# Reordering the side work at the first layer-1 attention step: output projection, FFN output and FFN hidden pieces around `attention8`

A Trainium2 kernel in Tile, reviewed for correctness before it was run.

## The reference

~~~python
import numpy as np
import jax
import jax.numpy as jnp
def _softmax(x, axis=-1):
    return jax.nn.softmax(x, axis=axis)
def _gelu(x):
    return jax.nn.gelu(x, approximate=True)
def _silu(x):
    return jax.nn.silu(x)
def _sigmoid(x):
    return jax.nn.sigmoid(x)
def _layernorm(x, axis=-1, eps=1e-05):
    m = jnp.mean(x, axis=axis, keepdims=True)
    v = jnp.var(x, axis=axis, keepdims=True)
    return (x - m) / jnp.sqrt(v + eps)
def _scatter_add(tgt, idx, src, axis=0):
    return tgt.at[idx].add(src)
def _segment_sum(src, seg, n):
    return jax.ops.segment_sum(src, seg, n)
kernel_name = 'mk_flamingo_gated_d2_seqx_r2_a54e1a'
def setup_inputs(seed: int=0):
    np.random.seed(seed)
    _w = jnp.asarray
    def _rec_inputs():
        import jax
        import jax.numpy as jnp
        _rk = jax.random.key(seed)
        x = -0.0002928 + 1 * jax.random.normal(jax.random.fold_in(_rk, 1), (8, 224, 512), jnp.float32)
        _lenS = 224 - jax.random.randint(jax.random.fold_in(_rk, 7), (8,), 0, max(1, 224 // 4) + 1, jnp.int32)
        _lenS2 = 750 - jax.random.randint(jax.random.fold_in(_rk, 8), (8,), 0, max(1, 750 // 4) + 1, jnp.int32)
        _ctx_1024P = jax.random.normal(jax.random.fold_in(_rk, 11), (8, 16, 512), jnp.float32)
        _ctx_1024c = jax.random.dirichlet(jax.random.fold_in(_rk, 511), 0.3 * jnp.ones((16,), jnp.float32), (8, 750))
        _ctx_1024t = jnp.einsum('bsk,bkd->bsd', _ctx_1024c, _ctx_1024P)
        _ctx_1024t = _ctx_1024t * jax.lax.rsqrt(jnp.mean(jnp.square(_ctx_1024t)) + 1e-12) * 0.953939
        ctx_1024 = -1.39393e-06 + 0.999914 * (_ctx_1024t + 0.3 * jax.random.normal(jax.random.fold_in(_rk, 611), (8, 750, 512), jnp.float32))
        _validS = jnp.arange(224)[None, :] < _lenS[:, None]
        _validS2 = jnp.arange(750)[None, :] < _lenS2[:, None]
        _causal = jnp.tril(jnp.ones((224, 224), dtype=bool))
        mask_BxSxS2_bf1 = jnp.ones((8, 224, 750), dtype=bool)
        _g = jax.random.normal(jax.random.fold_in(_rk, 9001), (2, 2), jnp.float32)
        _g = jnp.sign(_g) * jnp.maximum(jnp.abs(_g), 1.0) + (_g == 0) * 1.0
        g_xattn = _g[0]
        g_ffn = _g[1]
        return (x, ctx_1024, mask_BxSxS2_bf1, g_xattn, g_ffn)
    x, ctx_1024, mask_BxSxS2_bf1, g_xattn, g_ffn = _rec_inputs()
    def _L0_xattn_setup():
        import jax, jax.numpy as jnp
        import numpy as np
        EMBED_DIM = 512
        NUM_HEADS = 16
        DIM_K = EMBED_DIM // NUM_HEADS
        B, S = (2, 1024)
        key = jax.random.key(seed)
        ks = jax.random.split(key, 7)
        scale = 1.0 / np.sqrt(EMBED_DIM)
        return {'query': jax.random.normal(ks[0], (B, S, EMBED_DIM), dtype=jnp.float32), 'key': jax.random.normal(ks[1], (B, S, EMBED_DIM), dtype=jnp.float32), 'value': jax.random.normal(ks[2], (B, S, EMBED_DIM), dtype=jnp.float32), 'Wq': jax.random.normal(ks[3], (EMBED_DIM, EMBED_DIM), dtype=jnp.float32) * scale, 'Wk': jax.random.normal(ks[4], (EMBED_DIM, EMBED_DIM), dtype=jnp.float32) * scale, 'Wv': jax.random.normal(ks[5], (EMBED_DIM, EMBED_DIM), dtype=jnp.float32) * scale, 'Wo': jax.random.normal(ks[6], (EMBED_DIM, EMBED_DIM), dtype=jnp.float32) * scale}
    _L0_xattn_all = _L0_xattn_setup()
    _L0_xattn_in = {k: v for k, v in _L0_xattn_all.items() if k in ('Wq', 'Wk', 'Wv', 'Wo')}
    del _L0_xattn_all
    def _L0_ffn_setup():
        import jax, jax.numpy as jnp
        import numpy as np
        B, S, D_MODEL, D_HIDDEN = (4, 1024, 512, 2048)
        def act_quant(x):
            scale = 127.0 / jnp.clip(jnp.max(jnp.abs(x), axis=-1, keepdims=True), 1e-05)
            return jnp.clip(jnp.round(x * scale), -128, 127) / scale
        def weight_quant(w):
            scale = 1.0 / jnp.clip(jnp.mean(jnp.abs(w)), 1e-05)
            return jnp.clip(jnp.round(w * scale), -1, 1) / scale
        def bit_linear(x, w):
            xq = x + jax.lax.stop_gradient(act_quant(x) - x)
            wq = w + jax.lax.stop_gradient(weight_quant(w) - w)
            return jnp.einsum('bsd,hd->bsh', xq, wq)
        def depthwise_conv1d(x_bcl, w, b):
            y = jax.lax.conv_general_dilated(x_bcl, w, window_strides=(1,), padding=[(1, 1)], dimension_numbers=('NCH', 'OIH', 'NCH'), feature_group_count=x_bcl.shape[1])
            return y + b[None, :, None]
        key = jax.random.key(seed)
        ks = jax.random.split(key, 5)
        lim1 = 1.0 / np.sqrt(D_MODEL)
        lim2 = 1.0 / np.sqrt(D_HIDDEN)
        limc = 1.0 / np.sqrt(3.0)
        return {'x': jax.random.normal(ks[0], (B, S, D_MODEL), dtype=jnp.float32), 'w1': jax.random.uniform(ks[1], (D_HIDDEN, D_MODEL), jnp.float32, -lim1, lim1), 'conv_w': jax.random.uniform(ks[2], (D_HIDDEN, 1, 3), jnp.float32, -limc, limc), 'conv_b': jax.random.uniform(ks[3], (D_HIDDEN,), jnp.float32, -limc, limc), 'w2': jax.random.uniform(ks[4], (D_MODEL, D_HIDDEN), jnp.float32, -lim2, lim2)}
    _L0_ffn_all = _L0_ffn_setup()
    _L0_ffn_in = {k: v for k, v in _L0_ffn_all.items() if k in ('w1', 'conv_w', 'conv_b', 'w2')}
    del _L0_ffn_all
    def _L1_xattn_setup():
        import jax, jax.numpy as jnp
        import numpy as np
        DIM = 512
        HEAD_DIM = 64
        NUM_HEADS = DIM // HEAD_DIM
        SCALE = HEAD_DIM ** (-0.5)
        key = jax.random.key(seed)
        k_x, k_ctx, k_wq, k_wkv, k_wo = jax.random.split(key, 5)
        B, N, M = (2, 1024, 1024)
        x = jax.random.normal(k_x, (B, N, DIM), dtype=jnp.float32)
        context = jax.random.normal(k_ctx, (B, M, DIM), dtype=jnp.float32)
        mask = jnp.ones((B, N, M), dtype=bool)
        s = DIM ** (-0.5)
        Wq = jax.random.normal(k_wq, (DIM, DIM), dtype=jnp.float32) * s
        Wkv = jax.random.normal(k_wkv, (DIM, 2 * DIM), dtype=jnp.float32) * s
        Wo = jax.random.normal(k_wo, (DIM, DIM), dtype=jnp.float32) * s
        return {'x': x, 'context': context, 'mask': mask, 'Wq': Wq, 'Wkv': Wkv, 'Wo': Wo}
    _L1_xattn_all = _L1_xattn_setup()
    _L1_xattn_in = {k: v for k, v in _L1_xattn_all.items() if k in ('Wq', 'Wkv', 'Wo')}
    del _L1_xattn_all
    def _L1_ffn_setup():
        import jax, jax.numpy as jnp
        import numpy as np
        BLOCK = 16
        _GRID = jnp.array([0.0, 0.5, 1.0, 1.5, 2.0, 3.0, 4.0, 6.0], dtype=jnp.float32)
        _MID = jnp.array([0.25, 0.75, 1.25, 1.75, 2.5, 3.5, 5.0], dtype=jnp.float32)
        def fp4_quant_dequant(x):
            shape = x.shape
            xb = x.reshape(shape[:-1] + (shape[-1] // BLOCK, BLOCK))
            scale = jnp.max(jnp.abs(xb), axis=-1, keepdims=True) / 6.0
            scale = jnp.maximum(scale, jnp.float32(1e-12))
            xn = xb / scale
            idx = jnp.searchsorted(_MID, jnp.abs(xn))
            q = _GRID[idx] * jnp.sign(xn) * scale
            return q.reshape(shape)
        def fp4_linear(x, w):
            xq = fp4_quant_dequant(x)
            wq = fp4_quant_dequant(w)
            return jnp.einsum('bsk,nk->bsn', xq, wq)
        key = jax.random.key(seed)
        k1, k2, k3, k4 = jax.random.split(key, 4)
        H, I = (512, 1408)
        x = jax.random.normal(k1, (4, 2048, H), dtype=jnp.float32)
        w_gate = jax.random.normal(k2, (I, H), dtype=jnp.float32) * 0.02
        w_up = jax.random.normal(k3, (I, H), dtype=jnp.float32) * 0.02
        w_down = jax.random.normal(k4, (H, I), dtype=jnp.float32) * 0.02
        return {'x': x, 'w_gate': w_gate, 'w_up': w_up, 'w_down': w_down}
    _L1_ffn_all = _L1_ffn_setup()
    _L1_ffn_in = {k: v for k, v in _L1_ffn_all.items() if k in ('w_gate', 'w_up', 'w_down')}
    del _L1_ffn_all
    return {'x': x, 'ctx_1024': ctx_1024, 'mask_BxSxS2_bf1': mask_BxSxS2_bf1, 'g_xattn': g_xattn, 'g_ffn': g_ffn, 'L0_xattn_Wq': _L0_xattn_in['Wq'], 'L0_xattn_Wk': _L0_xattn_in['Wk'], 'L0_xattn_Wv': _L0_xattn_in['Wv'], 'L0_xattn_Wo': _L0_xattn_in['Wo'], 'L0_ffn_w1': _L0_ffn_in['w1'], 'L0_ffn_conv_w': _L0_ffn_in['conv_w'], 'L0_ffn_conv_b': _L0_ffn_in['conv_b'], 'L0_ffn_w2': _L0_ffn_in['w2'], 'L1_xattn_Wq': _L1_xattn_in['Wq'], 'L1_xattn_Wkv': _L1_xattn_in['Wkv'], 'L1_xattn_Wo': _L1_xattn_in['Wo'], 'L1_ffn_w_gate': _L1_ffn_in['w_gate'], 'L1_ffn_w_up': _L1_ffn_in['w_up'], 'L1_ffn_w_down': _L1_ffn_in['w_down']}
def reference(x, ctx_1024, mask_BxSxS2_bf1, g_xattn, g_ffn, L0_xattn_Wq, L0_xattn_Wk, L0_xattn_Wv, L0_xattn_Wo, L0_ffn_w1, L0_ffn_conv_w, L0_ffn_conv_b, L0_ffn_w2, L1_xattn_Wq, L1_xattn_Wkv, L1_xattn_Wo, L1_ffn_w_gate, L1_ffn_w_up, L1_ffn_w_down):
    import jax
    import jax.numpy as jnp
    def _L0_xattn_ref(query, key, value, Wq, Wk, Wv, Wo):
        import jax, jax.numpy as jnp
        import numpy as np
        EMBED_DIM = 512
        NUM_HEADS = 16
        DIM_K = EMBED_DIM // NUM_HEADS
        B, S = (2, 1024)
        b, s, e = query.shape
        def proj(x, W):
            y = x @ W.T
            return y.reshape(b, -1, NUM_HEADS, DIM_K).transpose(0, 2, 1, 3)
        q = proj(query, Wq)
        k = proj(key, Wk)
        v = proj(value, Wv)
        scores = jnp.einsum('bhqd,bhkd->bhqk', q, k) / jnp.sqrt(jnp.float32(DIM_K))
        attn = jax.nn.softmax(scores, axis=-1)
        x = jnp.einsum('bhqk,bhkd->bhqd', attn, v)
        x = x.transpose(0, 2, 1, 3).reshape(b, -1, e)
        return x @ Wo.T
    def _L0_ffn_ref(x, w1, conv_w, conv_b, w2):
        import jax, jax.numpy as jnp
        import numpy as np
        B, S, D_MODEL, D_HIDDEN = (4, 1024, 512, 2048)
        def act_quant(x):
            scale = 127.0 / jnp.clip(jnp.max(jnp.abs(x), axis=-1, keepdims=True), 1e-05)
            return jnp.clip(jnp.round(x * scale), -128, 127) / scale
        def weight_quant(w):
            scale = 1.0 / jnp.clip(jnp.mean(jnp.abs(w)), 1e-05)
            return jnp.clip(jnp.round(w * scale), -1, 1) / scale
        def bit_linear(x, w):
            xq = x + jax.lax.stop_gradient(act_quant(x) - x)
            wq = w + jax.lax.stop_gradient(weight_quant(w) - w)
            return jnp.einsum('bsd,hd->bsh', xq, wq)
        def depthwise_conv1d(x_bcl, w, b):
            y = jax.lax.conv_general_dilated(x_bcl, w, window_strides=(1,), padding=[(1, 1)], dimension_numbers=('NCH', 'OIH', 'NCH'), feature_group_count=x_bcl.shape[1])
            return y + b[None, :, None]
        h = bit_linear(x, w1)
        h = depthwise_conv1d(h.transpose(0, 2, 1), conv_w, conv_b)
        h = h.transpose(0, 2, 1)
        h = jax.nn.silu(h)
        return bit_linear(h, w2)
    def _L1_xattn_ref(x, context, mask, Wq, Wkv, Wo):
        import jax, jax.numpy as jnp
        import numpy as np
        DIM = 512
        HEAD_DIM = 64
        NUM_HEADS = DIM // HEAD_DIM
        SCALE = HEAD_DIM ** (-0.5)
        B, N, C = x.shape
        M = context.shape[1]
        H, D = (NUM_HEADS, HEAD_DIM)
        q = (x @ Wq).reshape(B, N, H, D).transpose(0, 2, 1, 3)
        kv = (context @ Wkv).reshape(B, M, 2, H, D).transpose(2, 0, 3, 1, 4)
        k, v = (kv[0], kv[1])
        attn = jnp.einsum('bhnd,bhmd->bhnm', q, k) * SCALE
        attn = jnp.where(mask[:, None, :, :], attn, -jnp.inf)
        attn = jax.nn.softmax(attn, axis=-1)
        out = jnp.einsum('bhnm,bhmd->bhnd', attn, v)
        out = out.transpose(0, 2, 1, 3).reshape(B, N, C)
        return out @ Wo
    def _L1_ffn_ref(x, w_gate, w_up, w_down):
        import jax, jax.numpy as jnp
        import numpy as np
        BLOCK = 16
        _GRID = jnp.array([0.0, 0.5, 1.0, 1.5, 2.0, 3.0, 4.0, 6.0], dtype=jnp.float32)
        _MID = jnp.array([0.25, 0.75, 1.25, 1.75, 2.5, 3.5, 5.0], dtype=jnp.float32)
        def fp4_quant_dequant(x):
            shape = x.shape
            xb = x.reshape(shape[:-1] + (shape[-1] // BLOCK, BLOCK))
            scale = jnp.max(jnp.abs(xb), axis=-1, keepdims=True) / 6.0
            scale = jnp.maximum(scale, jnp.float32(1e-12))
            xn = xb / scale
            idx = jnp.searchsorted(_MID, jnp.abs(xn))
            q = _GRID[idx] * jnp.sign(xn) * scale
            return q.reshape(shape)
        def fp4_linear(x, w):
            xq = fp4_quant_dequant(x)
            wq = fp4_quant_dequant(w)
            return jnp.einsum('bsk,nk->bsn', xq, wq)
        gate = fp4_linear(x, w_gate)
        y = fp4_linear(x, w_up)
        h = jax.nn.silu(gate) * y
        return fp4_linear(h, w_down)
    x = x + jnp.tanh(g_xattn[0]) * _L0_xattn_ref(_layernorm(x, axis=-1), ctx_1024, ctx_1024, L0_xattn_Wq, L0_xattn_Wk, L0_xattn_Wv, L0_xattn_Wo)
    x = x + jnp.tanh(g_ffn[0]) * _L0_ffn_ref(_layernorm(x, axis=-1), L0_ffn_w1, L0_ffn_conv_w, L0_ffn_conv_b, L0_ffn_w2)
    x = x + jnp.tanh(g_xattn[1]) * _L1_xattn_ref(_layernorm(x, axis=-1), ctx_1024, mask_BxSxS2_bf1, L1_xattn_Wq, L1_xattn_Wkv, L1_xattn_Wo)
    x = x + jnp.tanh(g_ffn[1]) * _L1_ffn_ref(_layernorm(x, axis=-1), L1_ffn_w_gate, L1_ffn_w_up, L1_ffn_w_down)
    return x
_drawn_inputs = setup_inputs
def setup_inputs(seed=0):
    import zlib
    import numpy as np
    out = dict(_drawn_inputs(seed))
    spreads = {'g_ffn': (-1.0, 0.2)}
    factors = {}
    for name, (base, spread) in spreads.items():
        noise = np.random.default_rng([zlib.crc32(name.encode()), seed]).standard_normal(out[name].shape)
        drawn = base * np.exp(spread * noise) if base else spread * noise
        out[name] = jnp.asarray(drawn.astype(out[name].dtype))
    for name, factor in factors.items():
        out[name] = (out[name] * factor).astype(out[name].dtype)
    return out
~~~

## The kernel before

This version passed the check below.

Parts that the change does not touch are left out, as marked.

~~~python
from contextlib import ExitStack
import concourse.bass as bass
import concourse.tile as tile
from concourse import mybir
from concourse.masks import make_identity
F32 = mybir.dt.float32
BF16 = mybir.dt.bfloat16
U8 = mybir.dt.uint8
I32 = mybir.dt.int32
AF = mybir.ActivationFunctionType
ALU = mybir.AluOpType
AX = mybir.AxisListType
B, S, D = 8, 224, 512
M = 750
TP = 112
TF = 128
NF = B * S // TF
NT = S // TP
KC = D // 128
MH = M // 2
CP = 125
NKT = M // CP
# ... lines 23 to 26 left out
CW = 352
QW = 704
BLK = 16
EPS = 1e-5
ROUND = 12582912.0
EXPONENT = 0x7F800000
STEP = 1.5 * 2.0**22
DOWN = 1.0 - 2.0**-23
MASKED = 3.0e38
class Net:
# ... lines 37 to 39 left out
    def pool(self, stack, name, bufs=1, side=None, space=None):
        kw = {}
        if side is not None:
            kw["side"] = side
        if space is not None:
            kw["space"] = space
        return stack.enter_context(self.tc.tile_pool(name=name, bufs=bufs, **kw))
    def ps(self, tag, shape, dtype=F32):
        pool, bufs = (self.psum, {"m": 2, "t": 1}[tag]) if tag in "mt" else self.core[tag]
        return pool.tile(shape, dtype, tag=tag, name=f"ps_{tag}", bufs=bufs)
    def psum_pool(self, stack, **tags):
        pool = self.pool(stack, "core", space=bass.MemoryType.PSUM)
        self.core.update({tag: (pool, bufs) for tag, bufs in tags.items()})
    def evac(self, dst, src):
        self.flip ^= 1
        if self.flip:
            self.nc.scalar.copy(dst, src)
        else:
            self.nc.vector.tensor_copy(dst, src)
    def setup(self):
# ... lines 60 to 64 left out
        self.ident = c.tile([128, 128], F32, name="ident")
        make_identity(nc, self.ident)
        self.ident16 = c.tile([128, 128], BF16, name="ident16")
        nc.vector.tensor_copy(self.ident16, self.ident)
        self.pick = c.tile([128, KC, CP], BF16, name="pick")
        self.spread_r = c.tile([128, 2, 128], BF16, name="spread")
        for g in range(KC):
            one = c.tile([128, 1], F32, name="one", bufs=2)
# ... lines 73 to 75 left out
        for k in range(2):
            own = c.tile([128, 2], F32, name="own", bufs=2)
# ... lines 78 to 83 left out
        self.stat = [
            [c.tile([TP, NT, 128], BF16, name=f"stat{layer}_{n}") for n in range(2)]
# ... lines 86 to 89 left out
        self.ones = c.tile([128, 128], F32, name="ones")
        nc.gpsimd.memset(self.ones, 1.0)
        self.neghalf = c.tile([128, NT], F32, name="neghalf")
        nc.gpsimd.memset(self.neghalf, -0.5)
        graw = c.tile([128, 4], F32, name="graw")
        nc.sync.dma_start(out=graw, in_=t["gates"])
        self.gate = c.tile([128, 4], F32, name="gate")
        nc.scalar.activation(self.gate, graw, AF.Tanh)
        self.cw = c.tile([128, NC0, 3], F32, name="cw")
        self.cb = c.tile([128, NC0], F32, name="cb")
# ... lines 100 to 102 left out
        self.mid = [dram.tile([S, D], F32, name=f"mid{b}") for b in range(B)]
        self.last = dram.tile([B * S, D], F32, name="last")
        self.wd = dram.tile([128, NC1, D], F32, name="wd_quantized")
        self.xp = self.pool(self.ctx, "x", side="left")
    def load_x(self, src):
        x = self.xp.tile([TP, NT, D], F32, name="x", bufs=3)
# ... lines 109 to 112 left out
    def norm_stats(self, x):
        nc = self.nc
        mv = self.small.tile([TP, NT, 2], F32, name="mv")
        for i in range(NT):
            st = self.small.tile([TP, 6], F32, name="st")
            nc.vector.bn_stats(st, x[:, i, :])
            nc.vector.bn_aggr(mv[:, i, :], st)
        ve = self.small.tile([TP, NT], F32, name="ve")
        nc.vector.tensor_scalar(ve, mv[:, :, 1], EPS, None, ALU.add)
        rstd = self.small.tile([TP, NT], F32, name="rstd")
        nc.gpsimd.tensor_tensor(rstd, ve, self.neghalf[:TP], ALU.pow)
        return mv, rstd
    def normed(self, pool, x, i, mv, rstd):
        xn = pool.tile([TP, D], F32, name="xn")
# ... lines 127 to 130 left out
    def transposed(self, dst, src, i):
        nc = self.nc
        half = src.dtype == BF16
        pt = self.ps("t", [128, KC, TP], BF16 if half else F32)
        ident = self.ident16 if half else self.ident
        for k in range(KC):
            nc.tensor.transpose(pt[:, k, :], src[:, k * 128 : (k + 1) * 128], ident[:TP, :TP])
        nc.scalar.copy(dst[:, :, i * TP : (i + 1) * TP], pt)
    def diagonals(self, cols):
        diags = []
        for col in cols:
            diags.append(self.small.tile([TP, TP], F32, name="diag", bufs=2))
# ... lines 143 to 152 left out
    def pin(self):
        last = {}
        for ins in list(self.nc.cur_bb.bb.instructions):
            if ins.engine not in (
                mybir.EngineType.PE,
                mybir.EngineType.DVE,
# ... lines 159 to 161 left out
            if ins.engine in last:
                self.tc.add_manual_dep(
# ... lines 164 to 171 left out
    def piece(self, queues):
        for queue in queues:
            while queue:
                try:
                    pe, dve, *last = next(queue[0])
                except StopIteration:
                    queue.pop(0)
                    continue
                self.owed += pe
# ... lines 181 to 184 left out
    def fill(self, us, *queues):
        while self.owed < us and self.piece(queues) is not None:
            pass
        self.owed = max(self.owed - us, 0)
    def pace(self, us, *queues):
        while self.behind < us and self.piece(queues) is not None:
            if self.apart:
                break
    def finish(self, queue):
        while self.piece([queue]) is not None:
            pass
        self.owed = 0
    def weight(self, name, ap):
        w = self.wpool.tile([128, KC, D], F32, name=name)
        self.nc.sync.dma_start(out=w, in_=ap.rearrange("(k p) e -> p k e", p=128))
        self.w[name] = w
    def load_ctx(self, n, c):
        ctx_b = self.t["ctx"][n % B].rearrange("(k p) m -> p k m", p=128)
        cx = self.att.tile([128, KC, MH], F32, name="cx", bufs=2)
        self.nc.sync.dma_start(out=cx, in_=ctx_b[:, :, c * MH : (c + 1) * MH])
        self.jobs.setdefault(n, {"b": n % B, "cx": []})["cx"].append(cx)
    def load_rest(self, n):
        b, job = n % B, self.jobs[n]
        job["x"] = self.load_x(self.t["x"][b] if n < B else self.mid[b])
        if n >= B:
            job["raw"] = self.load_masks(b)
    def keys(self, n, c, g):
        nc, job = self.nc, self.jobs[n]
        if "kT" not in job:
            job["kT"] = [
                self.att.tile([128, M], F32, name="kT", bufs=2 * KC) for _ in range(KC)
# ... lines 216 to 229 left out
    def queries(self, n):
# ... lines 231 to 234 left out
        xnT = pool.tile([128, KC, S], F32, name="xnT")
# ... lines 236 to 240 left out
        qT = job["qT"] = pool.tile([128, KC, S], F32, name="qT", bufs=2)
        for g0 in range(0, KC, 2):
            pq = self.ps("m", [128, 2, S])
            for g in range(g0, g0 + 2):
                for k in range(KC):
# ... lines 246 to 252 left out
                    if (g, k) != (g0 + 1, KC - 1):
                        yield 0.38, 0
            nc.scalar.mul(qT[:, g0 : g0 + 2, :], pq, (32 if n < B else 64) ** -0.5)
            yield 0.38, 0
    def keys_queries(self, n):
# ... lines 258 to 265 left out
    def values(self, n):
        nc, job = self.nc, self.jobs[n]
        v = job["v"] = []
        for j in range(NKT):
            v.append(self.att.tile([CP, D], F32, name="v", bufs=NKT))
# ... lines 271 to 288 left out
            yield 0.86, 0
    def project_out(self, n):
        nc, job = self.nc, self.jobs[n]
        x, aT = job["x"], job["aT"]
# ... lines 293 to 313 left out
    def stat_rows(self, st, val):
# ... lines 315 to 319 left out
        for part in range(3):
            piece = rows[:, :, :, :, part]
            nc.vector.tensor_copy(piece, left)
            if part < 2:
                rest = pool.tile([TP, NT, per, some], F32, name="rest", bufs=2)
                for i in range(NT):
                    nc.vector.tensor_tensor(rest[:, i], left[:, i], piece[:, i], ALU.subtract)
                left = rest
        def transposed():
            pt = self.ps("t", [128, NT, TP], BF16)
            for i in range(NT):
                nc.tensor.transpose(pt[:, i, :], st[:, i, :], self.ident16[:TP, :TP])
            sT = pool.tile([128, S], BF16, name="sT", bufs=2)
# ... lines 333 to 354 left out
    def attention16(self, n, early, late, beside):
        nc, pool, job = self.nc, self.att, self.jobs[n]
        kT, qT = job["kT"], job["qT"]
        rows = [slice(h * 32, (h + 1) * 32) for h in range(4)]
        part = pool.tile([TP, NT, KC, 4, 2], F32, name="part")
        for g in range(KC):
            for i in range(NT):
                for c in range(2):
                    sc = self.ps("quad", [TP, 4, 512])
                    for h, r in enumerate(rows):
                        nc.tensor.matmul(
                            sc[:, h, :MH],
                            lhsT=qT[r, g, i * TP : (i + 1) * TP],
                            rhs=kT[g][r, c * MH : (c + 1) * MH],
                            start=True,
                            stop=True,
                        )
                    nc.vector.tensor_reduce(part[:, i, g, :, c], sc[:, :, :MH], AX.X, ALU.max)
                    self.behind = 0
                    if n and g > 1 and (i, c) in ((0, 1), (1, 1)):
                        self.pace(0.1, beside)
                        self.fill(3.7 if self.behind > 0.5 else 1.72, early, late)
                    else:
                        self.fill(1.72, early, late)
                        if self.behind > 0.5:
                            self.fill(0.86, early)
        val = pool.tile([TP, NT, KC, 4], F32, name="val")
        nc.vector.tensor_reduce(
            val.rearrange("p t g h -> p (t g h)"),
            part.rearrange("p t g h c -> p (t g h) c"),
            AX.X,
            ALU.max,
            negate=True,
        )
        transposed = self.stat_rows(self.stat[0][n % 2], val.rearrange("p t g h -> p t h g"))
        self.fill(3.3, early, late)
        self.finish(early)
        sT = transposed()
        self.fill(0.7, late)
        self.behind = 0
        aT = job["aT"] = pool.tile([128, KC, S], F32, name="aT")
        for g in range(KC):
            pa = self.ps("pa", [128, 2, S])
            for j0 in range(0, NKT, 2):
                pw = self.ps("quad", [CP, 4, 512])
                k = kT[g][:, j0 * CP : (j0 + 2) * CP]
                self.weights_minus_max(
                    [(pw[:, h, : 2 * S], r, g, qT[:, g, :], k) for h, r in enumerate(rows)],
                    self.pick, sT, True,
                )
                p = pool.tile([CP, 4, 2 * S], F32, name="p", bufs=2)
                nc.scalar.activation(p, pw[:, :, : 2 * S], AF.Exp)
                self.behind = max(self.behind - 5.8, 0)
                self.pace(1.5, beside)
                self.fill(2.05, late)
                self.pace(4.0 if j0 + 2 < NKT else 0.5, beside)
                self.owed = 0
                for which in range(2):
                    for j in (j0, j0 + 1):
                        for h, r in enumerate(rows):
                            col = g * 128 + h * 32
                            nc.tensor.matmul(
                                pa[r, which, :],
                                lhsT=self.ones[:CP, r] if which else job["v"][j][:, col : col + 32],
                                rhs=p[:, h, (j - j0) * S : (j - j0 + 1) * S],
                                start=j == 0 and which == 0,
                                stop=j == NKT - 1 and which == 1,
                            )
            inv = pool.tile([128, 2, S], F32, name="inv")
            nc.vector.reciprocal(inv[:, 0, :], pa[:, 1, :])
            nc.vector.tensor_tensor(aT[:, g, :], pa[:, 0, :], inv[:, 0, :], ALU.mult)
            self.behind += 2.0
        self.finish(late)
    def load_masks(self, b):
        nc, t = self.nc, self.t
        raws = []
        for i in range(NT):
            raws.append(self.att.tile([TP, M], U8, name="mraw", bufs=2))
            nc.sync.dma_start(out=raws[i], in_=t["mask"][b, i * TP : (i + 1) * TP, :])
        return raws
    def masks(self, raws):
        nc = self.nc
        masks = []
        for raw in raws:
            mb = self.att.tile([TP, 2, MH], BF16, name="mbias", bufs=2)
            nc.gpsimd.tensor_scalar(
                mb.rearrange("p c k -> p (c k)"), raw, -1.0, MASKED, ALU.add, ALU.mult
            )
            masks.append(mb)
        return masks
    def weights_room(self, rows, width):
        p = self.att.tile([CP, 4, 2 * S], F32, name="p", bufs=2)
        return p.rearrange("p h q -> p (h q)")[:rows, : 2 * width].rearrange(
            "p (h k) -> p h k", h=2
        )
    def attention8(self, n, values, queue, beside):
        nc, pool, job = self.nc, self.att, self.jobs[n]
        kT, qT = job["kT"], job["qT"]
        rows = [slice(h * 64, (h + 1) * 64) for h in range(2)]
        masks = self.masks(job["raw"])
        total = pool.tile([TP, NT, 2, KC], F32, name="total")
        banks = {}
        def product(g, i, pT):
            if g % 2 == 0 and i == 0:
                banks["pa"] = self.ps("pa", [128, 2, S])
            for j in range(NKT):
                for h, r in enumerate(rows):
                    col = g * 128 + h * 64
                    nc.tensor.matmul(
                        banks["pa"][r, g % 2, i * TP : (i + 1) * TP],
                        lhsT=job["v"][j][:, col : col + 64],
                        rhs=pT[:, h, j * TP : (j + 1) * TP],
                        start=j == 0,
                        stop=j == NKT - 1,
                    )
        def divided(pair):
            inv = pool.tile([TP, NT, 2, 2], F32, name="invs", bufs=2)
            nc.vector.reciprocal(inv, total[:, :, :, 2 * pair : 2 * pair + 2])
            transposed = self.stat_rows(self.stat[1][pair], inv)
            yield 0, 1.3
            sT = transposed()
            yield 0.1, 0.3
            pi = self.ps("t", [128, 2, S])
            for k in range(2):
                nc.tensor.matmul(
                    pi[:, k, :], lhsT=self.spread_r[:, k, :], rhs=sT, start=True, stop=True
                )
            across = pool.tile([128, 2, S], F32, name="inv")
            nc.vector.tensor_copy(across, pi)
            yield 0.4, 0.6
            if pair == 0:
                job["aT"] = pool.tile([128, KC, S], F32, name="aT")
            nc.vector.tensor_tensor(
                job["aT"][:, 2 * pair : 2 * pair + 2, :], banks["pa"], across, ALU.mult
            )
            yield 0, 0.6
        before = None
        for slot in range(KC * NT):
            g, i = divmod(slot, NT)
            sc = [self.ps("half", [TP, 2, 512]) for _ in rows]
            for c in range(2):
                for h, r in enumerate(rows):
                    nc.tensor.matmul(
                        sc[h][:, c, :MH],
                        lhsT=qT[r, g, i * TP : (i + 1) * TP],
                        rhs=kT[g][r, c * MH : (c + 1) * MH],
                        start=True,
                        stop=True,
                    )
            nms = []
            for h in range(2):
                src = sc[h][:, :, :MH]
                mx = self.small.tile([TP, 1], F32, name="mx")
                nc.vector.tensor_tensor_reduce(
                    out=src,
                    in0=src,
                    in1=masks[i],
                    scale=1.0,
                    scalar=-MASKED,
                    op0=ALU.add,
                    op1=ALU.max,
                    accum_out=mx,
                )
                nms.append(self.small.tile([TP, 1], F32, name="nm"))
                nc.vector.tensor_scalar(nms[h], mx, -1.0e38, -1.0, ALU.max, ALU.mult)
            self.behind = 0
            self.pace(3.0, beside)
            if slot == 4:
                next(first)
            p = self.weights_room(TP, M)
            for h, us in enumerate((1.6, 1.0)):
                self.fill(us, queue)
                nc.scalar.activation(
                    p[:, h, :].rearrange("p (c k) -> p c k", c=2),
                    sc[h][:, :, :MH],
                    AF.Exp,
                    bias=nms[h],
                    accum_out=total[:, i, h, g : g + 1],
                )
            if n <= B + 1:
                self.pace(4.0, beside)
            self.fill(1.6, queue)
            if slot == 3:
                first = divided(0)
                next(first)
            if slot == 4:
                next(first)
            if slot == 1:
                self.finish(values)
            if slot:
                product(*before)
            if slot == 4:
                next(first)
            pT = self.weights_room(CP, NKT * TP)
            for h in range(2):
                pt = self.ps("half", [CP, 2, 512])
                half = NKT // 2
                for j in range(NKT):
                    nc.tensor.transpose(
                        pt[:, j // half, j % half * TP : (j % half + 1) * TP],
                        p[:, h, j * CP : (j + 1) * CP],
                        self.ident[:TP, :TP],
                    )
                nc.scalar.copy(
                    pT[:, h, :].rearrange("p (c k) -> p c k", c=2), pt[:, :, : half * TP]
                )
            before = g, i, pT
            if n <= B + 1:
                self.behind = max(self.behind - 4.0, 0)
                self.pace(3.0, beside)
            self.fill(1.6 if n < 2 * B - 1 else 3.3, queue)
        self.finish(queue)
        second = divided(1)
        next(second)
        def rest():
            yield next(second)
            product(*before)
            yield 1.3, 0
            yield next(second)
            yield next(second)
        return rest()
    def ternary(self, stage, dst, src):
        nc = self.nc
        part = self.small.tile([128, 8], F32, name="part", bufs=2)
        pieces = []
        for i in range(8):
            pieces.append(stage.tile([128, HID0 // 2], F32, name="wst", bufs=8))
            nc.sync.dma_start(out=pieces[i], in_=src(i))
        for i in range(8):
            nc.vector.tensor_reduce(
                part[:, i : i + 1], pieces[i], AX.X, ALU.add, apply_absolute_value=True
            )
            yield 0, 1.2
        psum = self.ps("t", [128, 8])
        nc.tensor.matmul(psum, lhsT=self.ones, rhs=part, start=True, stop=True)
        tot = self.small.tile([128, 1], F32, name="wtot", bufs=2)
        nc.vector.tensor_reduce(tot, psum, AX.X, ALU.add)
        mean = stage.tile([128, 1], F32, name="wmean", bufs=2)
        nc.vector.tensor_scalar(mean, tot, 1.0 / (D * HID0), 1e-5, ALU.mult, ALU.max)
        inv = self.small.tile([128, 1], F32, name="winv", bufs=2)
        nc.vector.reciprocal(inv, mean)
        for i in range(8):
            ch = pieces[i]
            nc.vector.tensor_scalar(ch, ch, inv, 1.0, ALU.mult, ALU.min)
            nc.vector.tensor_scalar(ch, ch, -1.0, ROUND, ALU.max, ALU.add)
            nc.vector.tensor_scalar(dst(i), ch, ROUND, None, ALU.subtract)
            yield 0, 1.9
        return mean
    def ffn0_weights(self, pool, stage):
        t = self.t
        self.w1 = pool.tile([128, KC, HID0], BF16, name="w1")
        self.w2 = pool.tile([128, NC0, D], BF16, name="w2")
        w2 = self.w2.rearrange("p (i c) e -> p i (c e)", c=4)
        def piece(i):
            return i // 2, slice(i % 2 * (HID0 // 2), (i % 2 + 1) * (HID0 // 2))
        def at(m, i):
            r, cols = piece(i)
            return m[:, r, cols]
        def src(m, i):
            r, cols = piece(i)
            return t[m][r * 128 : (r + 1) * 128, cols]
        m1 = yield from self.ternary(stage, lambda i: at(self.w1, i), lambda i: src("w1", i))
        m2 = yield from self.ternary(stage, lambda i: at(w2, i), lambda i: src("w2", i))
        nc = self.nc
        self.worth1 = pool.tile([128, 1], F32, name="worth1")
        nc.vector.tensor_scalar(self.worth1, m1, 1.0 / 127.0, None, ALU.mult)
        self.worth2 = pool.tile([128, 1], F32, name="worth2")
        nc.vector.tensor_scalar(
            self.worth2, m2, 0.5 / 127.0, self.gate[:, 2:3], ALU.mult, ALU.mult
        )
    def ffn0_setup(self, pool):
        self.hp = [pool.tile([128, 2, S + 2], F32, name=f"hp{i}") for i in range(2)]
        for h in self.hp:
            self.nc.gpsimd.memset(h, 0.0)
    def row_scales(self, most, least, worth):
        nc = self.nc
        mc = self.small.tile([TP, 1], F32, name="mc")
        nc.vector.tensor_scalar(mc, most, least, None, ALU.max)
        rc = self.small.tile([TP, 1], F32, name="rc")
        nc.vector.reciprocal(rc, mc)
        up = self.small.tile([TP, 1], F32, name="up")
        nc.vector.tensor_scalar(up, rc, 127.0, None, ALU.mult)
        down = self.small.tile([TP, 1], F32, name="down", bufs=6)
        nc.vector.tensor_tensor(down, mc, worth[:TP], ALU.mult)
        return up, down
    def ffn0(self, pool, n):
        nc, job = self.nc, self.jobs[n]
        x = job["x"]
        mv, rstd = self.norm_stats(x)
        yield 0, 2.0
        xqT = pool.tile([128, KC, S], BF16, name="xqT")
        downs, xqs = [], []
        for i in range(NT):
            xn = self.normed(pool, x, i, mv, rstd)
            most = self.small.tile([TP, 1], F32, name="most")
            nc.vector.tensor_reduce(most, xn, AX.X, ALU.max, apply_absolute_value=True)
            up, down = self.row_scales(most, 1e-5, self.worth1)
            downs.append(down)
            nc.vector.tensor_scalar(xn, xn, up, ROUND, ALU.mult, ALU.add)
            xqs.append(pool.tile([TP, D], BF16, name="xq", bufs=2))
# ... lines 655 to 661 left out
        bc = pool.tile([128, S], F32, name="bc")
# ... lines 663 to 665 left out
        hs = job["hs"] = pool.tile([128, NC0, S], F32, name="hs")
        mx = pool.tile([128, 2, S], F32, name="hmx")
        top = mx[:, 0, :]
        ys = {}
        def product(g):
# ... lines 671 to 683 left out
            y = ys[g] = pool.tile([128, 2, S], F32, name="y", bufs=3)
# ... lines 685 to 722 left out
        for g in range(ng + 2):
# ... lines 724 to 734 left out
            if g >= 2:
                dve += 0.7 + gated(g - 2)
            yield (0.8 if g < ng else 0), dve, g < ng
        pm = self.ps("t", [TP, NT, 128])
        for i in range(NT):
            nc.tensor.transpose(pm[:, i, :], top[:, i * TP : (i + 1) * TP], self.ident)
        most = [self.small.tile([TP, 1], F32, name="most") for _ in range(NT)]
# ... lines 742 to 751 left out
        uc = pool.tile([128, S], F32, name="bc")
# ... lines 753 to 766 left out
    def ffn0_out(self, n, banks="t"):
        nc, job = self.nc, self.jobs[n]
        x, hq = job["x"], job["hq"]
        for i in range(NT):
            po = self.ps(banks[i % len(banks)], [TP, D])
            for c in range(NC0):
# ... lines 773 to 778 left out
                )
                if c % 4 == 3 and c < NC0 - 1:
                    yield 0.86, 0
            xi = x[:, i, :]
# ... lines 783 to 788 left out
    def fp4_steps(self, pool, dst, src, n, bufs=1):
        nc = self.nc
        rows, nb = src.shape[0], n // BLK
        def new(name, width):
            if isinstance(pool, dict):
                return pool[name]
            most = D if n <= D else QW
            full = most * width // n
            return pool.tile([rows, full], F32, name=f"{name}{most}", bufs=bufs)[:, :width]
# ... lines 798 to 819 left out
    def fp4_weights(self, work, puts):
# ... lines 821 to 827 left out
        def load(n):
            _, src, r, c0, width = pieces[n]
            raw = work.tile([128, D], F32, name="wraw", bufs=2)[:, :width]
# ... lines 831 to 840 left out
        for n in range(len(pieces)):
            ahead = load(n + 1) if n + 1 < len(pieces) else None
            q = work.tile([128, D], F32, name="wq4", bufs=2)[:, : pieces[n][-1]]
            yield from self.fp4_steps(work, q, raw, pieces[n][-1])
# ... lines 845 to 853 left out
    def sent(self, work, dst):
        def put(pt, k, r):
            nk = pt.shape[1]
            some = work.tile([128, 4, 128], F32, name="wsome", bufs=2)
# ... lines 858 to 862 left out
    def ffn1_in(self, work, f, x, xn, xqT, bufs):
        nc = self.nc
        nc.sync.dma_start(out=x, in_=self.last[f * TF : (f + 1) * TF, :])
        st = self.small.tile([TF, 6], F32, name="st1")
        nc.vector.bn_stats(st, x)
        mv = self.small.tile([TF, 2], F32, name="mv1")
        nc.vector.bn_aggr(mv, st)
        ve = self.small.tile([TF, 1], F32, name="ve1")
        nc.vector.tensor_scalar(ve, mv[:, 1:2], EPS, None, ALU.add)
        rstd = self.small.tile([TF, 1], F32, name="rstd1")
# ... lines 873 to 904 left out
    def ffn1_out(self, pool, f, x, h, wd):
        nc = self.nc
        hqT = pool.tile([128, NC1, TF], F32, name="hqT", bufs=2)
# ... lines 908 to 918 left out
        y = pool.tile([TF, D], F32, name="yout", bufs=2)
        nc.vector.scalar_tensor_tensor(y, po, self.gate[:, 3:4], x, ALU.mult, ALU.add)
        nc.sync.dma_start(out=self.out[f * TF : (f + 1) * TF, :], in_=y)
    def ffn1_first(self):
        some = self.wpool.tile([128, KC, D], F32, name="wk")
        flat = self.wpool.tile([128, KC * D], F32, name="wq")
# ... lines 925 to 936 left out
    def ffn1_head(self, work, beside):
        h = self.head
        flat = self.wpool.tile([128, KC * D], F32, name="wv")
        h["h"].append(flat[:, :HID1])
        room = self.att.tile([128, KC, MH], F32, name="cx", bufs=2)
# ... lines 942 to 950 left out
        for f in range(2):
# ... lines 952 to 959 left out
            ):
                yield cost
                if i % 5 == 2 and i < 25:
                    yield next(ahead)
            yield from ahead
            if f == 0:
                beside.append(quantized(h["h"][f]))
    def ffn1(self, pool, wd):
        def quantized(h):
# ... lines 969 to 977 left out
        for f in range(2, NF):
            h = pool.tile([TF, HID1], F32, name="h", bufs=3)
            for _ in self.ffn1_hidden(
                xqT, h, lambda: pool.tile([TF, CW], F32, name="gth", bufs=2), banks
# ... lines 982 to 984 left out
            if f + 1 < NF:
                x = pool.tile([TF, D], F32, name="xf", bufs=5)
                xn = pool.tile([TF, D], F32, name="xn1", bufs=2)
                xqT = pool.tile([128, KC, TF], F32, name="xqT1", bufs=2)
                for _ in self.ffn1_in(pool, f + 1, x, xn, xqT, 2):
                    pass
            quantized(h)
            self.ffn1_out(pool, *waiting.pop(0), wd)
        for tile_ in waiting:
            self.ffn1_out(pool, *tile_, wd)
    def run(self):
        t = self.t
        self.setup()
        self.owed, self.behind, self.jobs, self.w = 0, 0, {}, {}
        self.copy = self.nc.scalar.copy
        right, w0 = ExitStack(), ExitStack()
        self.wpool = self.pool(self.ctx, "attw", side="right")
        self.att = self.pool(right, "att", side="right")
        self.psum_pool(right, pa=1)
        banks = ExitStack()
        self.psum_pool(banks, quad=1)
        w0pool = self.pool(w0, "ffn0w", side="left")
        stage_stack = ExitStack()
        sources = (
            {"wk": t["L0_Wk"], "wq": t["L0_Wq"], "wv": t["L0_Wv"], "wo": t["L0_Wo"]},
            {
                "wk": t["L1_Wkv"][:, :D],
                "wq": t["L1_Wq"],
                "wv": t["L1_Wkv"][:, D:],
                "wo": t["L1_Wo"],
            },
        )
        self.load_ctx(0, 0)
        self.weight("wk", sources[0]["wk"])
        self.load_ctx(0, 1)
        self.load_rest(0)
        for name in ("wq", "wv", "wo"):
            self.weight(name, sources[0][name])
        beside = [self.ffn0_weights(w0pool, self.pool(stage_stack, "stage", side="left"))]
        self.finish([self.keys(0, 0, g) for g in range(KC)] + [self.queries(0), self.keys(0, 1, 0)])
        prep = ExitStack()
        def last_weights():
            w0.close()
            w1pool = self.pool(self.ctx, "ffn1w", side="left")
            self.wg = w1pool.tile([128, KC, HID1], F32, name="wg")
            self.wu = w1pool.tile([128, KC, HID1], F32, name="wu")
            self.ppool = self.pool(prep, "prep", side="left")
            yield from self.fp4_weights(
                self.ppool,
                (
                    (self.kept(self.wg), t["w_gate"], HID1, D),
                    (self.kept(self.wu), t["w_up"], HID1, D),
                    (self.sent(self.ppool, self.wd), t["w_down"], D, HID1),
                ),
            )
        for n in range(2 * B):
            if n + 1 == B:
                self.weight("wk", sources[1]["wk"])
                self.weight("wq", sources[1]["wq"])
            if n == B:
                self.weight("wv", sources[1]["wv"])
                banks.close()
                self.psum_pool(banks, half=2)
            if n == 1:
                stage_stack.close()
                f0pool = self.pool(w0, "ffn0", side="left")
                self.ffn0_setup(f0pool)
            if 1 <= n <= B:
                beside.append(self.ffn0(f0pool, n - 1))
            if n == B:
                beside += [self.ffn0_out(B - 1), last_weights()]
            early, late = [], []
            if n == 0:
                early += [self.keys(0, 1, g) for g in range(1, KC)]
            if 2 <= n <= B:
                early.append(self.ffn0_out(n - 2, ("t", "pa")))
            if n + 1 < 2 * B:
                late.append(self.keys_queries(n + 1))
            else:
                beside.insert(0, self.ffn1_first())
                late.append(self.ffn1_head(self.ppool, beside))
            if n < B:
                if n:
                    early.append(self.project_out(n - 1))
                self.attention16(n, early + [self.values(n)], late, beside)
                self.finish(beside)
                continue
            values, ends = self.values(n), rest if n > B else iter(())
            def mixed(values=values, ends=ends):
                for k, cost in enumerate(values):
                    yield cost
                    if k % 2:
                        yield next(ends, (0, 0))
            queue = early + [mixed(), self.project_out(n - 1)] + late
            values = queue[: len(early) + 1]
            rest = self.attention8(n, values, queue, beside)
            if n == B:
                self.weight("wo", sources[1]["wo"])
        self.finish(beside)
        self.finish([rest, self.project_out(2 * B - 1)])
        self.pin()
        prep.close()
        banks.close()
        right.close()
        with ExitStack() as last:
            self.psum_pool(last, big=2, th=1)
            wdpool = self.pool(last, "ffn1d", side="left")
            wd = wdpool.tile([128, NC1, D], F32, name="wd")
            self.nc.sync.dma_start(out=wd, in_=self.wd)
            self.ffn1(self.pool(last, "ffn1", side="right"), wd)
def kernel(
    x,
    ctx_1024,
    mask_BxSxS2_bf1,
    g_xattn,
    g_ffn,
    L0_xattn_Wq,
    L0_xattn_Wk,
    L0_xattn_Wv,
    L0_xattn_Wo,
    L0_ffn_w1,
    L0_ffn_conv_w,
    L0_ffn_conv_b,
    L0_ffn_w2,
    L1_xattn_Wq,
    L1_xattn_Wkv,
    L1_xattn_Wo,
    L1_ffn_w_gate,
    L1_ffn_w_up,
    L1_ffn_w_down,
):
    import numpy as np
    import concourse.bacc as bacc
    from concourse.bass_utils import run_bass_kernel_spmd
    def laid(a):
        return np.ascontiguousarray(a)
    arrays = {
        "x": laid(x),
        "ctx": laid(np.transpose(ctx_1024, (0, 2, 1))),
        "mask": laid(mask_BxSxS2_bf1).view(np.uint8),
        "maskT": laid(np.transpose(mask_BxSxS2_bf1, (0, 2, 1))).view(np.uint8),
        "gates": laid(np.broadcast_to(np.concatenate([g_xattn, g_ffn]), (128, 4))),
        "L0_Wq": laid(np.transpose(L0_xattn_Wq)),
        "L0_Wk": laid(np.transpose(L0_xattn_Wk)),
        "L0_Wv": laid(np.transpose(L0_xattn_Wv)),
        "L0_Wo": laid(np.transpose(L0_xattn_Wo)),
        "w1": laid(np.transpose(L0_ffn_w1)),
        "w2": laid(
            np.transpose(
                np.reshape(np.transpose(L0_ffn_w2), (4, 4, 128, D)), (0, 2, 1, 3)
            )
        ).reshape(4 * 128, 4 * D),
        "conv_w": laid(np.transpose(np.reshape(L0_ffn_conv_w, (NC0, 128, 3)), (1, 0, 2))),
        "conv_b": laid(np.transpose(np.reshape(L0_ffn_conv_b, (NC0, 128)))),
        "L1_Wq": laid(L1_xattn_Wq),
        "L1_Wkv": laid(L1_xattn_Wkv),
        "L1_Wo": laid(L1_xattn_Wo),
        "w_gate": laid(L1_ffn_w_gate),
        "w_up": laid(L1_ffn_w_up),
        "w_down": laid(L1_ffn_w_down),
    }
    nc = bacc.Bacc("TRN2", target_bir_lowering=False, num_devices=1)
    t = {
        name: nc.dram_tensor(
            f"in_{name}", a.shape, mybir.dt.from_np(a.dtype), kind="ExternalInput"
        ).ap()
        for name, a in arrays.items()
    }
    out = nc.dram_tensor("out_0", (B * S, D), F32, kind="ExternalOutput").ap()
    with tile.TileContext(nc) as tc, ExitStack() as ctx:
        Net(ctx, tc, t, out).run()
    r = run_bass_kernel_spmd(nc, [{f"in_{k}": a for k, a in arrays.items()}], core_ids=[0])
    return np.reshape(r.results[0]["out_0"], (B, S, D))
~~~

## The change

At step `n == B` the layer-0 FFN of the last batch runs beside the first layer-1 attention, and it must read `x` after the layer-0 attention residual has been added. The change puts `project_out(B - 1)` at the head of the queue and passes it to `attention8` as `soon`. While `soon` is pending, the first two `pace(..., beside)` calls are held back, and `self.finish(soon)` completes it by the end of slot 0. Steps above `B` keep their order: values, then the previous projection, then the next keys and queries.

~~~diff
--- before.py
+++ after.py
@@ -446,9 +446,9 @@
         p = self.att.tile([CP, 4, 2 * S], F32, name="p", bufs=2)
         return p.rearrange("p h q -> p (h q)")[:rows, : 2 * width].rearrange(
             "p (h k) -> p h k", h=2
         )
-    def attention8(self, n, values, queue, beside):
+    def attention8(self, n, soon, values, queue, beside):
         nc, pool, job = self.nc, self.att, self.jobs[n]
         kT, qT = job["kT"], job["qT"]
         rows = [slice(h * 64, (h + 1) * 64) for h in range(2)]
         masks = self.masks(job["raw"])
@@ -517,9 +517,10 @@
                 )
                 nms.append(self.small.tile([TP, 1], F32, name="nm"))
                 nc.vector.tensor_scalar(nms[h], mx, -1.0e38, -1.0, ALU.max, ALU.mult)
             self.behind = 0
-            self.pace(3.0, beside)
+            if not soon:
+                self.pace(3.0, beside)
             if slot == 4:
                 next(first)
             p = self.weights_room(TP, M)
             for h, us in enumerate((1.6, 1.0)):
@@ -530,9 +531,9 @@
                     AF.Exp,
                     bias=nms[h],
                     accum_out=total[:, i, h, g : g + 1],
                 )
-            if n <= B + 1:
+            if n <= B + 1 and not soon:
                 self.pace(4.0, beside)
             self.fill(1.6, queue)
             if slot == 3:
                 first = divided(0)
@@ -558,8 +559,9 @@
                 nc.scalar.copy(
                     pT[:, h, :].rearrange("p (c k) -> p c k", c=2), pt[:, :, : half * TP]
                 )
             before = g, i, pT
+            self.finish(soon)
             if n <= B + 1:
                 self.behind = max(self.behind - 4.0, 0)
                 self.pace(3.0, beside)
             self.fill(1.6 if n < 2 * B - 1 else 3.3, queue)
@@ -1074,11 +1076,16 @@
                 for k, cost in enumerate(values):
                     yield cost
                     if k % 2:
                         yield next(ends, (0, 0))
-            queue = early + [mixed(), self.project_out(n - 1)] + late
+            queue = [mixed()] + late
+            if n == B:
+                early.insert(0, self.project_out(n - 1))
+                queue = early + queue
+            else:
+                queue.insert(1, self.project_out(n - 1))
             values = queue[: len(early) + 1]
-            rest = self.attention8(n, values, queue, beside)
+            rest = self.attention8(n, early[:1], values, queue, beside)
             if n == B:
                 self.weight("wo", sources[1]["wo"])
         self.finish(beside)
         self.finish([rest, self.project_out(2 * B - 1)])
~~~

## The check

The check is the build for the chip, then a run in the instruction-level simulator with its race detector on. The run must end, and the outputs must be finite and agree with the reference within bounds. The ways it can end:

A. it passes
B. a data race: two accesses to the same memory (SBUF, PSUM or DRAM) that nothing orders, a PSUM bank conflict among them
C. a semaphore race: a wait that different increments can meet, or an increment or clear that is not ordered with a wait and can change what the wait sees
D. deadlock or hang: instructions wait on each other for ever, whether the build finds the cycle, the simulator stops, or the run times out
E. NaN or inf turns up in an output or on the way
F. wrong values: finite, but they differ from the reference by more than the check allows
G. a read of memory that was never written or still holds another tile's data, or an access out of bounds
H. the build refuses the kernel: no space, an operand or instruction that the hardware rules do not allow, or a check of the builder such as low-precision accumulation
I. the chip stops the program with an error

## The review, before the run

**Data order of `x` (what the change aims at).** `ffn0(B-1)` starts with `mv, rstd = self.norm_stats(x)`, and `project_out(B-1)` supplies the attention residual. Before the change, `self.pace(3.0, beside)` in slot 0 traced the statistics ahead of the projection. Now both early paces test `not soon`, and `self.finish(soon)` precedes the third. This order is right.

**List handling.** `soon`, `values` and `queue` are separate lists over the same generators. An exhausted generator raises StopIteration again and is popped, so nothing runs twice. At `n == B`, `len(early)` is 2 and `values` is projection, FFN output, `mixed()`. Above `B`, `early` is empty, `soon` is `[]`, and the queue order is as before. Safe.

**Weights and `aT`.** L1 `wo` is still loaded after `attention8` returns at `n == B`, so the projection reads L0 `wo`. `aT` of B-1 is complete after `attention16`, and it is now consumed before `divided(0)` needs the slot. Safe.

**`pa`.** `ffn0_out(B-2, ("t", "pa"))` ends by `self.finish(values)` in slot 1, before `product(*before)` takes `pa`. Safe.

**`finish([])` in every slot.** It only zeroes `owed`, so the later fill takes slightly more work. The queue order stays the same.

**PSUM tag `t`, one buffer.** This is the doubtful place. `ffn0_out` holds its first accumulator, `po = self.ps(banks[i % len(banks)], [TP, D])`, in `t` over four pieces. It yields 0.86 after c = 3, 7 and 11. `ffn0` sends its bf16 `xq` through `transposed`, which also takes `self.ps("t", ...)`. `pin()` chains instructions per engine in traced order, PE included, so the scheduler cannot lift a later matmul over a blocked transpose.

Old trace at `n == B`, slot 0:
- Before any output matmul, `pace(3.0)` takes the FFN statistics (2.0) and at least one more piece.
- `fill(1.6)` takes output pieces 1 and 2, leaving 0.12 owed.
- `fill(1.0)` takes piece 3 (0.98, still short) and piece 4, so the `t` tile is closed and evacuated.
- Only then does the next `pace` run, so `t` is never open across one.

New trace:
- The three fills of slot 0 go to the projection, and `finish(soon)` ends it with `owed = 0`.
- `pace(3.0, beside)` takes the statistics (2.0) and the first row tile's quantisation, by estimate about 2 us of DVE work, and stops.
- `fill(1.6, queue)` takes `ffn0_out` pieces 1 and 2, 1.72 in all. Eight of sixteen matmuls are in `t`, and the group is open.
- Slot 1 sets `behind = 0` and calls `self.pace(3.0, beside)`, because `soon` is now empty. The second row tile's quantisation costs about 2, below 3.0. The transposes into `t` should be traced in this `pace` too.
- Only afterwards does `fill(1.6)` trace output pieces 3 and 4.

In that order the transpose waits for the only `t` slot. The slot is released after the evacuation of `po`. The evacuation needs matmuls c = 8 to 15, which the pin places after the transpose on PE. That is a cycle, and the build would find it.

The exact yields between quantisation and `bc` are not shown. The cycle is avoided if the second quantisation piece holds no transpose and is costed at 3.0 or more. It is also avoided if no use of `t` is traced in slot 1's first `pace`. From the ops shown (one 512-wide reduce of about 0.6, three 512-wide scalar ops of about 0.35 each, four tiny ones), 3.0 looks too high.

**Other PSUM.** `m` (2), `t` (1), `pa` (1) and two `half` tiles of two banks each make eight banks, as before. No pace runs while the projection is open.

**Numerics.** The last batch's FFN input moves closer to the reference. No new uninitialised read or index appears.

Least trust: the half-finished `ffn0_out` accumulator in `t` across the first `pace` of slot 1.

A 26%, B 1%, C 1%, D 66%, E 1%, F 2%, G 1%, H 2%, I 0%.

Forecast: D.

## The result

The version deadlocked.

~~~text
DeadlockException: Deadlock detected!
Tile mraw_8853 (needed by I-8854, InstDMACopy from kernel.py::433) is waiting for a slot of tag 'mraw' (without tag= or offset=, a tile's tag is its name) of pool 'att' (bufs=2); all of that tag's slots are held by mraw_7951, mraw_7953.
Tile mbias_8646 (needed by I-8647, InstTensorScalarPtr from kernel.py::440) is waiting for a slot of tag 'mbias' (without tag= or offset=, a tile's tag is its name) of pool 'att' (bufs=2); all of that tag's slots are held by mbias_7763, mbias_7765.
Tile x_7949 (needed by I-7950, InstDMACopy from kernel.py::109) is waiting for a slot of tag 'x' (without tag= or offset=, a tile's tag is its name) of pool 'x' (bufs=3); all of that tag's slots are held by x_5007, x_5971, x_6939.
Tile cx_7947 (needed by I-7948, InstDMACopy from kernel.py::204) is waiting for a slot of tag 'cx' (without tag= or offset=, a tile's tag is its name) of pool 'att' (bufs=2); all of that tag's slots are held by cx_6937, cx_7031.
Tile ps_t_7879 (needed by I-7880, InstMatmult from kernel.py::137) is waiting for a slot of tag 't' of pool 'psum' (bufs=1); all of that tag's slots are held by ps_t_7841.
If the tiles on a line above must be live at the same time, raise bufs= for their tag or give some of them another tag.
  line 1161, in kernel: with tile.TileContext(nc) as tc, ExitStack() as ctx:
~~~

## The repair

A later version passed the same check. Against the failing version:

~~~diff
--- before.py
+++ after.py
@@ -1053,19 +1053,19 @@
                 self.ffn0_setup(f0pool)
             if 1 <= n <= B:
                 beside.append(self.ffn0(f0pool, n - 1))
             if n == B:
                 beside += [self.ffn0_out(B - 1), last_weights()]
             early, late = [], []
             if n == 0:
                 early += [self.keys(0, 1, g) for g in range(1, KC)]
             if 2 <= n <= B:
-                early.append(self.ffn0_out(n - 2, ("t", "pa")))
+                early.append(self.ffn0_out(n - 2, ("t", "pa") if n < B else ("m",)))
             if n + 1 < 2 * B:
                 late.append(self.keys_queries(n + 1))
             else:
                 beside.insert(0, self.ffn1_first())
                 late.append(self.ffn1_head(self.ppool, beside))
             if n < B:
                 if n:
                     early.append(self.project_out(n - 1))
                 self.attention16(n, early + [self.values(n)], late, beside)
~~~

## Why

**The line of the message that matters.** `Tile ps_t_7879 (needed by I-7880, InstMatmult from kernel.py::137) is waiting for a slot of tag 't' of pool 'psum' (bufs=1); all of that tag's slots are held by ps_t_7841.` By the printed numbering, line 137 is the `nc.tensor.transpose` in `Net.transposed`.

**Who holds and who waits.** Tiles and instructions share one counter. `mbias_7763` and `mbias_7765` are the two masks of step B, since `mbias_8646` begins the next step's.

- Slot 0 of step B, counted on from I-7766: `total` 1, scores and maxima 14, `p` 1, activations 2, `pT` with its transposes and copies 17. Then come the projection 12, the FFN statistics and `xqT` 12, and the first row's quantisation 15. That is 74, so the next number is 7841: the first accumulator of `ffn0_out(B-2)`, in `t`.
- After it come eight matmuls, slot 1's scores and maxima (14) and the second row's quantisation (15). That is 37, so the next number is 7879: the FFN's tile for transposing a quantised row.

The 12 of the projection and the 15 per row rest partly on left-out lines, but both sums close exactly.

**How the order came about.** The change put `project_out` at the head of the queue, so slot 0's fills went to it. `self.finish(soon)` then left `owed` at 0. `pace(3.0, beside)` traced the statistics and one row's quantisation. `self.fill(1.6, ...)` took two pieces of `ffn0_out` (2 × 0.86 = 1.72) and stopped with 8 of 16 matmuls in `t`. In slot 1 `soon` was empty, so `self.pace(3.0, beside)` ran before any further fill and traced transposes into the same one-buffer tag.

**The cycle.** In code order the holder comes first: eight matmuls into `ps_t_7841`. The waiter I-7880 follows, and the holder's other eight matmuls and its evacuation come after that. `pin()` chains instructions per engine, PE among them. I-7880 waits for `ps_t_7841` to be released, and that needs matmuls which the chain puts behind I-7880.

In the old order slot 0's fills took `ffn0_out` pieces 1 and 2 (0.12 left over), then piece 3 (0.98, short of 1.0), then piece 4. That closed the accumulator before the next `pace`.

**The other lines of the message follow from this.** `x_5007`, three loads before `x_7949`, fits batch B-2, whose `x` the stuck `ffn0_out` still needs. Step B's masks stay held because its attention cannot go on. That blocks the next masks, and through them the raw masks after those. The `cx` line fits the same stall, though the lines that read `cx` are left out.

**The repair.** It is one line: `("t", "pa") if n < B else ("m",)`. At step B, `ffn0_out(B-2)` now accumulates in `m`, which has two buffers, so its accumulator, left open across a `pace`, no longer holds the only `t` slot. That cures the cycle: the waiting edge is gone, and nothing in the check was loosened. The `n < B` branch keeps the old banks for the `attention16` steps. Taking `ffn0_out` off `pa` at step B has nothing to do with this message.

**Not settled.** The exact yields in `ffn0` are left out; that `m` suffices is shown only by the pass. Closing `ffn0_out`'s first row before slot 1's `pace` should also break the cycle (not run), as might leaving out the pin (not run).

## On a chip

The build finds the cycle, so no program reaches a chip. If the transpose were forced into the bank of the open sum, it would do harm: by the Trainium skill's "PSUM — Partial Sum Buffer", a transpose of 2-byte elements never accumulates but overwrites and clears the bank's written-bits, so the half-made FFN output would be lost without an error.

## The review in hindsight

The review named the cause and chose the right letter. The deciding step was to carry the budgets through slot 0 with numbers: "`fill(1.6, queue)` takes `ffn0_out` pieces 1 and 2, 1.72 in all. Eight of sixteen matmuls are in `t`, and the group is open." It then noticed that slot 1 paces before it fills, "because `soon` is now empty", and that `pin()` fixes the order on PE.

Doing the same sum for the old order made the finding firm. There piece 3 ends at 0.98 against 1.0, so piece 4 is still taken and the accumulator closes in time.

It left open the exact yields up to `bc`, above all the cost of the second row's quantisation, which it estimated and marked as an estimate. The tile numbers bear out the order: 37 numbers lie between the two `t` tiles, which is eight matmuls, slot 1's scores and maxima, and one row's quantisation. No real flaw shows.

## What to carry to other kernels

When side work is cut into pieces by cost budgets, list at each cut which PSUM accumulators are still open and how many buffers their tag has. A one-buffer tag must not be open at a cut if other work placed there takes the same tag and a per-engine order is pinned. Moving an item in such a queue can shift the later cuts, so redo the budget sums for the items behind it as well. An order that passed before may have been safe only because of where its cuts fell.
